# A change to a kernel

A Trainium2 kernel in raw Bass. Each change is traced through the code before it is run; then its result is given, and at the end why.

## The kernel

This version passes the check below. Parts that the changes do not touch are left out, as marked.

~~~python
from contextlib import ExitStack, contextmanager
import concourse.bass as bass
from concourse import mybir
P = 128
BATCH, SEQ, D = 16, 64, 256
TOK = BATCH * SEQ
NT = TOK // P
KC = D // P
BANK = 512
EPS_LN = 1e-5
ALU = mybir.AluOpType
ACT = mybir.ActivationFunctionType
AX = mybir.AxisListType
F32 = mybir.dt.float32
BF16 = mybir.dt.bfloat16
# ... lines 16 to 23 stand in the diff
    def take(self, *dims, rows=P, dt=F32):
        n = 1
        for d in dims:
            n *= d
        words = (n + 1) // 2 if dt == BF16 else n
        assert self.at + words <= self.cols, (self.at, words, self.cols)
        ap = self.tensor[0:rows, self.at:self.at + words]
        self.at += words
# ... lines 32 to 38 left out
    def clear(self):
        self.at = 0
class Named:
    pass
class Kit:
    @contextmanager
    def stage(self, *names):
        nc = self.nc
        self.serial += 1
        named = {n: nc.alloc_semaphore(f"{n}_{self.serial}") for n in names}
        if self.former:
            nc.clear_and_free_semaphores(self.former)
        self.former = list(named.values())
        with nc.Block() as block:
            yield block, named
class Chain:
    def __init__(self, eng, sem):
        self.eng, self.sem, self.n = eng, sem, 0
    def step(self, ins):
        self.n += 1
        ins.then_inc(self.sem, 1)
        self.eng.wait_ge(self.sem, self.n)
    def add(self, ins):
        self.n += 1
        ins.then_inc(self.sem, 1)
    def settle(self):
        self.eng.wait_ge(self.sem, self.n)
def bc(ap, dim, n):
    lst = [list(p) for p in ap.ap]
    lst.insert(dim, [0, n])
    return bass.AP(tensor=ap.tensor, offset=ap.offset, ap=lst)
# ... lines 70 to 74 left out
        def _(sp):
            sp.dma_start(k.x, k.dram["x"].rearrange("b t d -> (b t) d").rearrange("(j p) d -> p j d", p=P)).then_inc(s["x_in"], 16)
            sp.dma_start(causal, k.dram["const_causal"]).then_inc(s["causal_in"], 16)
            sp.dma_start(k.rev, k.dram["const_rev"]).then_inc(s["x_in"], 16)
            sp.wait_ge(s["x_in"], 32)
        @block.vector
        def _(dve):
            nc.vector.memset(k.eps, EPS_LN).then_inc(s["halves"], 1)
            dve.wait_ge(s["causal_in"], 16)
            nc.vector.tensor_copy(k.causal, causal).then_inc(s["halves"], 1)
            dve.wait_ge(s["ident"], 1)
            nc.vector.tensor_copy(k.ident16, k.ident).then_inc(s["halves"], 1)
        @block.gpsimd
        def _(pool):
            nc.gpsimd.memset(k.ident, 0.0).then_inc(s["zeroed"], 1)
            pool.wait_ge(s["zeroed"], 1)
            nc.gpsimd.affine_select(out=k.ident, in_=k.ident, compare_op=ALU.not_equal, fill=1.0, base=0,
                                    pattern=[[-1, P]], channel_multiplier=1).then_inc(s["ident"], 1)
def layernorm(k, eps=EPS_LN):
    nc, x, h, hT, ps = k.nc, k.x, k.h, k.hT, k.ps
    stats, mv, std, rstd = k.nstats, k.nmv, k.nstd, k.nrstd
    with k.stage("stats", "aggr", "veps", "std", "rstd", "normed", "turned", "hT") as (block, s):
# ... lines 97 to 112 left out
        def _(pe):
            for j in range(NT):
                pe.wait_ge(s["normed"], j + 1)
                for c in range(KC):
                    at = (j % 4) * P
                    last = nc.tensor.transpose(ps[:, (j // 4) * KC + c, at:at + P], h[:, j, c * P:(c + 1) * P], k.ident)
                last.then_inc(s["turned"], 1)
        @block.scalar
        def _(act):
            act.wait_ge(s["veps"], 1)
            nc.scalar.activation(std, std, ACT.Sqrt).then_inc(s["std"], 1)
            for half in range(2):
                act.wait_ge(s["turned"], 4 * half + 4)
                for c in range(KC):
                    nc.scalar.copy(hT[:, c, half * BANK:(half + 1) * BANK], ps[:, half * KC + c, :]).then_inc(s["hT"], 1)
NORM_SEMS = ("n_stats", "n_aggr", "n_std", "n_rstd", "n_shift", "n_normed", "n_turned", "n_hT")
def norm_front(k, s, dve, i):
    nc = k.nc
    for j in (2 * i, 2 * i + 1):
        nc.vector.bn_stats(k.nstats[:, j, :], k.x[:, j, :]).then_inc(s["n_stats"], 1)
    for j in (2 * i, 2 * i + 1):
        dve.wait_ge(s["n_stats"], j + 1)
        nc.vector.bn_aggr(k.nmv[:, j, :], k.nstats[:, j, :]).then_inc(s["n_aggr"], 1)
def norm_back(k, s, dve, i):
    nc = k.nc
    pair = slice(2 * i, 2 * i + 2)
    dve.wait_ge(s["n_std"], i + 1)
    nc.vector.reciprocal(k.nrstd[:, pair], k.nstd[:, pair]).then_inc(s["n_rstd"], 1)
    dve.wait_ge(s["n_rstd"], i + 1)
    nc.vector.scalar_tensor_tensor(k.nshift[:, pair], k.nmv[:, pair, 0], -1.0, k.nrstd[:, pair], ALU.mult, ALU.mult).then_inc(s["n_shift"], 1)
def norm_root(k, s, act, i):
    nc = k.nc
    act.wait_ge(s["n_aggr"], 2 * i + 2)
    nc.scalar.activation(k.nstd[:, 2 * i:2 * i + 2], k.nmv[:, 2 * i:2 * i + 2, 1], ACT.Sqrt, bias=k.eps).then_inc(s["n_std"], 1)
def norm_scale(k, s, act, i):
    nc = k.nc
    act.wait_ge(s["n_shift"], i + 1)
    for j in (2 * i, 2 * i + 1):
        nc.scalar.activation(k.h[:, j, :], k.x[:, j, :], ACT.Identity, bias=k.nshift[:, j:j + 1],
                             scale=k.nrstd[:, j:j + 1]).then_inc(s["n_normed"], 1)
def norm_turn(k, s, pe, i, banks):
# ... lines 154 to 156 left out
    for jj in range(2):
        pe.wait_ge(s["n_normed"], 2 * i + jj + 1)
# ... lines 159 to 162 left out
def norm_copy(k, s, act, i, banks):
    nc = k.nc
    act.wait_ge(s["n_turned"], i + 1)
    nc.scalar.copy(k.hT[:, :, 2 * i * P:(2 * i + 2) * P],
                   k.ps[:, banks[i % 2], :].rearrange("p (c t) -> p c t", c=KC)).then_inc(s["n_hT"], 1)
def norm_scalar_part(k, s, act, banks):
    for i in range(NT // 2):
        norm_root(k, s, act, i)
        if i:
            norm_scale(k, s, act, i - 1)
        if i >= 2:
            norm_copy(k, s, act, i - 2, banks)
    norm_scale(k, s, act, NT // 2 - 1)
    norm_copy(k, s, act, NT // 2 - 2, banks)
    norm_copy(k, s, act, NT // 2 - 1, banks)
def load_L1_attn(k, w, sem):
    d, eng = k.dram, k.nc.sync
    w.wab = w.region.take(KC, P)
    w.wout = w.region.take(D, rows=64)
    w.bias = w.region.take(2, rows=64)
    w.bout = w.region.take(D)
    eng.dma_start(w.wab, d["L1_attn_WabT"].rearrange("(c p) s -> p c s", p=P)).then_inc(sem, 16)
    eng.dma_start(w.wout, d["L1_attn_WoutT"]).then_inc(sem, 16)
    eng.dma_start(w.bias, d["L1_attn_bab"]).then_inc(sem, 16)
    eng.dma_start(w.bout, row_on_all(d["L1_attn_bout"])).then_inc(sem, 16)
# ... lines 188 to 250 stand in the diff
    w.krep = w.region.take(2, 2, NT, SEQ)
    w.vt = w.region.take(BATCH, GQA_KV * GQA_D)
    w.gmask = w.region.take(2 * GQA_G)
    n, cols = 4, NT * SEQ
    for row in range(4):
        src = d["ctxK"][row]
        eng.dma_start(w.krep[32 * row:32 * row + 32, :, :, :, :].rearrange("p c i j t -> p (c i) (j t)"),
                      bass.AP(tensor=src.tensor, offset=src.offset, ap=[[0, GQA_G], [n * cols, GQA_D], [cols, n], [1, cols]])).then_inc(sem, 16)
    for half in range(2):
# ... lines 260 to 262 left out
def stage_gqa(k, w):
    nc, ps, x = k.nc, k.ps, k.x
# ... lines 265 to 279 left out
    with k.stage("hzero", "hd", "spread", "vzero", "vones", "vals", "scored", "maxed", "centred", "expd", "turned", "copied",
# ... lines 281 to 345 left out
        def _(act):
            def queries(u):
# ... lines 348 to 350 left out
                for b in range(2):
                    ins = nc.scalar.copy(hd[64 * b:64 * b + 64, u % 3, :, b * SEQ:(b + 1) * SEQ],
# ... lines 353 to 384 left out
        def _(dve):
# ... lines 386 to 394 left out
            def finish(u):
# ... lines 396 to 406 left out
                xv = x[:, j, :].rearrange("p (c f) -> p c f", c=2)[:, :, 64 * ip:64 * ip + 64]
# ... lines 408 to 425 left out
NH, DH = 16, 64
class Latent:
    def __init__(self, room, more, kk, kvt, pm, turned_room):
        self.kk = kk
        self.kvt = kvt
        self.pm = pm
# ... lines 432 to 440 left out
def attend(k, block, s, t, key_rows, q_of, q_hooks, scale, causal=None, turn_banks=(2, 3)):
    nc, ps, x = k.nc, k.ps, k.x
    @block.tensor
    def _(pe):
        def scores(h):
# ... lines 446 to 452 left out
            for b in range(BATCH):
                tok, at = b * SEQ, (b // 2) * SEQ
                last = nc.tensor.matmul(ps[64 * (b % 2):64 * (b % 2) + 64, 4 + hh, at:at + SEQ],
                                        q_of(h)[:, tok:tok + SEQ], t.kk[r0:r1, tok:tok + SEQ],
                                        start=causal is None, stop=True, skip_group_check=causal is not None,
                                        tile_position=(r0, 64 * (b % 2)))
# ... lines 459 to 468 left out
        def weigh(u):
# ... lines 470 to 472 left out
            for n in range(8):
                jp, b = divmod(n, 2)
# ... lines 475 to 504 left out
    def _(act):
        def copy_context(u, hh):
            act.wait_ge(s["pv"], u + 1)
            for jj in range(2):
                dst = t.ctxT[64 * hh:64 * hh + 64, u, :].rearrange("p (a j b q) -> p a j b q", j=2, b=2, q=SEQ)[:, :, jj]
                src = ps[64 * jj:64 * jj + 64, 6:8, :].rearrange("p c (a b e q) -> p (c a) b e q", a=2, b=2, e=2)[:, :, :, hh]
                nc.scalar.copy(dst, src).then_inc(s["ctx"], 1)
        for h in range(NH + 7):
# ... lines 513 to 519 left out
            if 4 <= h < NH + 4:
# ... lines 521 to 524 left out
                nc.scalar.copy(t.pT[:, (g // 2) % 2, g % 2, :, :].rearrange("p a b -> p (a b)"), ps[:, turn_banks[g % 2], :]).then_inc(s["copied"], 1)
# ... lines 526 to 536 left out
    def _(dve):
# ... lines 538 to 567 left out
        for i in range(NT // 2):
            dve.wait_ge(s["out"], i + 1)
            xv = x[:, 2 * i:2 * i + 2, :].rearrange("p a b -> p (a b)")
            nc.vector.tensor_tensor(xv, xv, ps[:, (0, 1, 4, 5)[i], :], ALU.add).then_inc(s["added"], 1)
            dve.wait_ge(s["added"], i + 1)
            norm_front(k, s, dve, i)
            norm_back(k, s, dve, i)
# ... lines 575 to 581 stand in the diff
    w.kckv = r.take(NH, DH)
    w.wo = r.take(NH, D)
    w.raw = r.take(8, DH)
    w.rope = r.take(2, DH)
    eng.dma_start(w.wq, d[L + "Wq"].rearrange("(h p) d -> p h d", p=P)).then_inc(sem, 16)
    n = 16
    if L == "L1_xattn_":
        w.kcqT = r.take(NH, 2, P, rows=96)
        eng.dma_start(w.kcqT, d[L + "kcqT"].rearrange("h (a q) p -> q h a p", a=2)).then_inc(sem, 16)
    else:
        w.kcq = r.take(NH, 192)
        eng.dma_start(w.table, d["const_rope192"]).then_inc(sem, 16)
        n = 32
        eng.dma_start(w.kcq, d[L + "w_kc_q"].rearrange("h p q -> p h q")).then_inc(sem, 16)
    for hh in range(2):
        rows = slice(64 * hh, 64 * hh + 64)
        eng.dma_start(w.qr[rows, :, :], d[L + "qrT"].rearrange("(a e) r q -> e r a q", e=2)[hh]).then_inc(sem, 16)
        eng.dma_start(w.kr[rows, :, :], d[L + "krT"].rearrange("(a e) r q -> e r a q", e=2)[hh]).then_inc(sem, 16)
        for jp in range(4):
            b0 = 4 * jp + 2 * hh
            eng.dma_start(w.raw[rows, 2 * jp:2 * jp + 2, :], d["ctx_512"][b0:b0 + 2].rearrange("b t d -> t b d")).then_inc(sem, 16)
    eng.dma_start(w.kckv, d[L + "w_kc_kv"].rearrange("h p q -> p h q")).then_inc(sem, 16)
# ... lines 604 to 616 stand in the diff
            def first_products(g):
                if g >= 2:
                    pe.wait_ge(s["c1s"], g - 1)
                for a in range(2):
                    for i in range(4):
                        h = 4 * g + i
                        r = slice(64 * (h % 2), 64 * (h % 2) + 64)
# ... lines 624 to 626 left out
                last.then_inc(s["c1"], 1)
            def output_products(g):
                if g:
                    pe.wait_ge(s["pms"], g)
                for i in range(4):
                    h = 4 * g + i
                    last = nc.tensor.matmul(ps[64 * (h % 2):64 * (h % 2) + 64, 2, (i // 2) * D:(i // 2 + 1) * D],
                                            w.kckv[:, h, :], w.wo[:, h, :], start=True, stop=True,
                                            tile_position=(0, 64 * (h % 2)))
                last.then_inc(s["pm"], 1)
# ... lines 637 to 675 stand in the diff
                last = nc.tensor.transpose(ps[:, 6 + n // 4, (n % 4) * P:(n % 4 + 1) * P],
                                           kvd[:, n, :, :].rearrange("p a d -> p (a d)"), k.ident)
            last.then_inc(s["kkT"], 1)
# ... lines 679 to 688 stand in the diff
                act.wait_ge(s["c1"], g + 1)
                cv = c1[:, :, 4 * g:4 * g + 4, :].rearrange("p a (i e) d -> p e a i d", e=2)
                for e in range(2):
                    ins = nc.scalar.copy(cv[:, e], ps[0:96, 5 * (g % 2) + e, 0:256].rearrange("p (a i d) -> p a i d", a=2, i=2))
# ... lines 693 to 702 stand in the diff
            cos, sin = bc(w.rope[:, 0, :], 1, 8), w.rope[:, 1, :]
            for e in range(2):
                o, i = slice(32 * e, 32 * e + 32), slice(32 - 32 * e, 64 - 32 * e)
                nc.vector.tensor_tensor(tmp[:, :, o], w.raw[:, :, i], bc(sin[:, o], 1, 8), ALU.mult).then_inc(s["rope"], 1)
            dve.wait_ge(s["rope"], 2)
            nc.vector.tensor_tensor(w.raw, w.raw, cos, ALU.mult).then_inc(s["rope"], 1)
            dve.wait_ge(s["rope"], 3)
            nc.vector.tensor_tensor(w.raw, w.raw, tmp, ALU.add).then_inc(s["rope"], 1)
            dve.wait_ge(s["rope"], 4)
            nc.vector.tensor_copy(kvd, bc(w.raw, 2, 2)).then_inc(s["dup"], 1)
            dve.wait_ge(s["vzero"], 1)
# ... lines 714 to 747 stand in the diff
    with k.stage(*CORE_SEMS) as (block, s):
        def pe_q(pe, h):
            u, half = divmod(h, 2)
            if u >= 1:
                pe.wait_ge(s["q_ready"], 2 * u - 1 + half)
            for c in range(KC):
                last = nc.tensor.matmul(ps[:, half, :], nf[:, c, 2 * u:2 * u + 2, :].rearrange("p h d -> p (h d)"),
                                        k.hT[:, c, half * BANK:(half + 1) * BANK], start=c == 0, stop=c == KC - 1)
            last.then_inc(s["q_proj"], 1)
        def act_q(act, h):
# ... lines 758 to 761 left out
            nc.scalar.copy(qb[:, u % 2, half * BANK:(half + 1) * BANK], ps[:, half, :]).then_inc(s["q_ready"], 1)
# ... lines 763 to 767 left out
def stage_L2_xattn(k, w):
    nc, ps = k.nc, k.ps
    k.work.clear()
    qf = k.work.take(KC, NH, 192)
    pm = k.work.take(NH // 2, D)
    kk = k.work.take(TOK)
    kvt = k.work.take(8, 2, DH)
# ... lines 775 to 781 stand in the diff
    ro = w.region.take(2, 2, BANK, rows=96)
    sn = k.h.rearrange("p j d -> p (j d)")[0:96, 0:2 * BANK].rearrange("p (a t) -> p a t", a=2)
    swapped = ps[0:96, 0:2, :].rearrange("p a (b t) -> p a b t", t=SEQ)
    swapped = bass.AP(tensor=swapped.tensor, offset=swapped.offset + BANK,
                      ap=[list(swapped.ap[0]), [-BANK, 2]] + [list(e) for e in swapped.ap[2:]])
    with k.stage("cosed", "sined", "roped", *CORE_SEMS) as (block, s):
# ... lines 788 to 809 left out
        def dve_q(dve, v):
# ... lines 811 to 814 left out
            nc.vector.tensor_tensor(rv, ps[0:96, 0:2, :].rearrange("p a (b t) -> p a b t", t=SEQ),
                                    bc(w.table[:, 0, :, :], 2, 8), ALU.mult).then_inc(s["cosed"], 1)
            if v:
                dve.wait_ge(s["roped"], v)
            nc.vector.tensor_tensor(sn.rearrange("p a (b t) -> p a b t", t=SEQ), swapped,
                                    bc(w.table[:, 1, :, :], 2, 8), ALU.mult).then_inc(s["sined"], 1)
        def copy_q(act, v):
# ... lines 822 to 826 left out
            nc.scalar.copy(qb[r, (h // 2) % 2, half * BANK:(half + 1) * BANK], ps[r, 2, :]).then_inc(s["q_ready"], 1)
# ... lines 828 to 831 left out
        def _(pool):
            for v in range(2 * NH):
                pool.wait_ge(s["cosed"], v + 1)
                pool.wait_ge(s["sined"], v + 1)
                nc.gpsimd.tensor_tensor(ro[:, v % 2, :, :], ro[:, v % 2, :, :], sn, ALU.add).then_inc(s["roped"], 1)
# ... lines 837 to 847 left out
    w.mark = r.at
# ... lines 849 to 851 left out
    w.wo = r.take(NH, D)
    w.rope = k.fixed.take(2, DH)
# ... lines 854 to 869 left out
def stage_L3_attn(k, w):
    nc, ps = k.nc, k.ps
    k.work.clear()
    EPS = 1e-6
    pm = k.work.take(NH // 2, D)
    kk = k.work.take(TOK)
    kvt = k.work.take(8, 2, DH)
# ... lines 877 to 884 left out
    kr = qb[:, 2, :].rearrange("p (a d) -> p a d", d=DH)
    with k.stage("lat", "sq", "mean", "std", "rstd", "qn", "km", "kvn", "kra", "krb") as (block, s):
        @block.tensor
        def _(pe):
            pe.wait_ge(w.sem, w.loaded)
            for j in range(NT):
                for c in range(KC):
                    last = nc.tensor.matmul(ps[:, j, 0:384], k.hT[:, c, j * P:(j + 1) * P], w.all[:, c, :],
                                            start=c == 0, stop=c == KC - 1)
                last.then_inc(s["lat"], 1)
# ... lines 895 to 925 left out
    with k.stage("vzero", "t_qn", "t_km", "c_qn", "c_km", "c_lat", "t_kv", "nope", "noped", "pm", "pms", "kvs") as (block, s):
# ... lines 927 to 958 left out
        def _(pool):
            nc.gpsimd.memset(kvt, 0.0).then_inc(s["vzero"], 1)
        @block.scalar
        def _(act):
            for g in range(4):
                act.wait_ge(s["pm"], g + 1)
                nc.scalar.copy(pm[:, 2 * g:2 * g + 2, :].rearrange("p a d -> p (a d)"), ps[:, 7, :]).then_inc(s["pms"], 1)
        @block.vector
        def _(dve):
            for g in range(2):
                dve.wait_ge(s["t_qn"], g + 1)
                for a in range(2):
                    ins = nc.vector.tensor_scalar(qnT[:, a, g * BANK:(g + 1) * BANK], ps[0:96, 2 * g + a, :], w.qw[:, a:a + 1], None,
# ... lines 972 to 975 left out
                for jp in range(2):
                    ins = nc.vector.tensor_copy(
# ... lines 978 to 989 left out
    w.region.at = w.mark
# ... lines 991 to 1024 left out
        def _(pool):
            for v in range(2 * NH):
                q = qb[hi, (v // 2) % 3, (v % 2) * BANK:(v % 2 + 1) * BANK]
                pool.wait_ge(s["q_top"], v + 1)
                pool.wait_ge(s["cosed"], v + 1)
                pool.wait_ge(s["sined"], 2 * v + 2)
                nc.gpsimd.tensor_tensor(q, q, sn[hi, v % 2, :], ALU.add).then_inc(s["q_ready"], 1)
# ... lines 1032 to 1038 left out
def pick_first(k, chain, vals, f, sel, picked=None):
# ... lines 1040 to 1078 left out
    nc, ps, x, E = k.nc, k.ps, k.x, 8
# ... lines 1080 to 1142 left out
        def _(pool):
            for q in range(2 * E):
                pool.wait_ge(s["w_top"], q + 1)
                nc.gpsimd.tensor_tensor(w_rest[:, q % 2], half_weights(q), w_top[:, q % 2], ALU.subtract).then_inc(s["w_rest"], 1)
# ... lines 1147 to 1223 left out
    nc, ps, x, E = k.nc, k.ps, k.x, 8
# ... lines 1225 to 1279 left out
        def _(pool):
            for q in range(2 * E):
                pool.wait_ge(s["w_top"], 2 * q + 2)
                for i, t in enumerate(half_weights(q)):
                    nc.gpsimd.tensor_tensor(w_rest[:, q % 2, i], t, w_top[:, q % 2, i], ALU.subtract).then_inc(s["w_rest"], 1)
# ... lines 1285 to 1385 left out
BLOCKS = (TOK - 32) // P + 32
def stage_L2_ffn(k, w):
    nc, ps, x, h, E = k.nc, k.ps, k.x, k.h, 32
    MAGIC = 1.5 * 2 ** 23
    GROUP, LOADS, STORES, TURNED, WEIGHTS = 3, 4, 3, 3, 4
# ... lines 1391 to 1397 left out
    before, every = r.take(P, dt=BF16), r.take(P, dt=BF16)
# ... lines 1399 to 1403 left out
    table = r.take(BLOCKS, dt=I32)
# ... lines 1405 to 1413 left out
        loaded = lambda g: (s[f"slots{g % LOADS}"], 16 * (g // LOADS + 1))
# ... lines 1415 to 1539 left out
            nc.vector.tensor_scalar(table[row], passed[row], E - 1.0, float(KC * D), ALU.min, ALU.mult).then_inc(s["table"], 1)
# ... lines 1541 to 1567 left out
    nc, ps, x, E, R = k.nc, k.ps, k.x, 8, 64
# ... lines 1569 to 1604 left out
        def _(act):
            act.wait_ge(s["shifted"], 1)
            nc.scalar.activation(pr, pr, ACT.Exp).then_inc(s["exps"], 1)
            for j in range(NT):
                act.wait_ge(s["turned"], j + 1)
                if j >= 2:
                    act.wait_ge(s["y"], j - 1)
                nc.scalar.copy(lowT[:, j % 2, :], ps[:, 2 + j % 2, :]).then_inc(s["copied"], 1)
# ... lines 1613 to 1633 left out
    w.bias = r.take(3, KC)
# ... lines 1635 to 1638 left out
    eng.dma_start(w.bias, d[p + "bias"]).then_inc(sem, 16)
# ... lines 1640 to 1643 left out
    nc, ps, x = k.nc, k.ps, k.x
# ... lines 1645 to 1654 left out
        def _(pe):
            pe.wait_ge(w.sem, w.loaded)
            for i, t in enumerate((w.q, w.k)):
                for m in range(2):
                    for half in range(2):
                        for c in range(KC):
                            last = nc.tensor.matmul(ps[:, 4 * i + 2 * m + half, :], t[:, c, m * P:(m + 1) * P],
                                                    k.hT[:, c, half * BANK:(half + 1) * BANK], start=c == 0, stop=c == KC - 1)
                    last.then_inc(s["qk"], 1)
        @block.gpsimd
        def _(pool):
            pool.wait_ge(w.sem, w.loaded)
            nc.gpsimd.tensor_tensor(x, x, bc(w.bo, 1, NT), ALU.add).then_inc(s["xb"], 1)
        @block.vector
        def _(dve):
            dve.wait_ge(w.sem, w.loaded)
            for g in range(2):
                nc.vector.tensor_scalar(bk[:, g, :], w.bias[:, 1, :], w.pmask[:, g:g + 1], None, ALU.mult).then_inc(s["bk"], 1)
            for m in range(2):
                dve.wait_ge(s["qk"], m + 1)
                nc.vector.tensor_scalar(qT[:, m, :], ps[:, 2 * m:2 * m + 2, :].rearrange("p a b -> p (a b)"), w.bias[:, 0, m:m + 1], None,
                                        ALU.add).then_inc(s["copied"], 1)
        @block.scalar
        def _(act):
            act.wait_ge(w.sem, w.loaded)
            act.wait_ge(s["bk"], 2)
            for m in range(2):
                act.wait_ge(s["qk"], m + 3)
                for g in range(2):
                    nc.scalar.activation(kexp[:, m, g, :], ps[:, 4 + 2 * m:6 + 2 * m, :].rearrange("p a b -> p (a b)"), ACT.Identity,
                                         bias=bk[:, g, m:m + 1], scale=w.pmask[:, g:g + 1]).then_inc(s["copied"], 1)
# ... lines 1686 to 1689 left out
        def _(sp):
            sp.wait_ge(s["blank"], 1)
            sp.dma_start(k.sorted_in.rearrange("(b p) d -> p b d", p=P), bc(blank, 1, BLOCKS)).then_inc(s["cleared"], 16)
            sp.wait_ge(s["cleared"], 16)
# ... lines 1694 to 1757 left out
        def _(pool):
            nc.gpsimd.memset(vblk, 0.0).then_inc(s["vzero"], 1)
            nc.gpsimd.memset(blank, 0.0).then_inc(s["blank"], 1)
# ... lines 1761 to 1832 left out
    w.rows = r.take(2, NH0)
# ... lines 1834 to 1847 left out
    for half in range(2):
# ... lines 1849 to 1853 left out
def stage_L0_attn(k, w):
    nc, ps, x = k.nc, k.ps, k.x
# ... lines 1856 to 1861 left out
    mark = k.work.at, r.at
# ... lines 1863 to 1867 left out
    dst = lambda n: qk[:, n, :] if n < 4 else vf[:, n - 4, :]
# ... lines 1869 to 1922 left out
    with k.stage("z", "az", "e", "ln", "ea", "g", "sq", "ss", "lns", "rinv", "unit", "vT", "vc", "wn") as (block, s):
# ... lines 1924 to 1940 left out
        def _(pool):
            nc.gpsimd.tensor_tensor(gate.rearrange("p j (h d) -> p (j h) d", d=DV0), gate.rearrange("p j (h d) -> p (j h) d", d=DV0),
                                    bc(w.norm, 1, NT * NH0), ALU.mult).then_inc(s["wn"], 1)
        @block.scalar
        def _(act):
# ... lines 1946 to 1951 left out
            for n in (0, 2):
                for m in (n, n + 1):
# ... lines 1954 to 1956 left out
                    nc.scalar.activation(rinv[:, m % 2, :], ps[0:96, 2 * (m % 2):2 * (m % 2) + 2, :].rearrange("p a b -> p (a b)"), ACT.Ln,
                                         bias=1e-6).then_inc(s["lns"], 1)
# ... lines 1959 to 1988 left out
    k.work.at, r.at = mark
    ot = k.hT.rearrange("p c t -> p (c t)")
    o_tm = k.work.take(NT, 384)
    spare = Region(k.h.rearrange("p j d -> p (j d)"), NT * D)
# ... lines 1993 to 2008 left out
    with k.stage(*names) as (block, s):
# ... lines 2010 to 2018 left out
        def _(pe):
# ... lines 2020 to 2027 left out
            def products(h, q, bank):
                n, rows = h // 3, slice(32 * (h % 3), 32 * (h % 3) + 32)
                for j in range(NT):
                    for half, own in enumerate(halves):
                        last = nc.tensor.matmul(ps[own, bank, j * SEQ:(j + 1) * SEQ], qk[rows, 2 + n, tokens(j, half)],
                                                qk[rows, q + n, tokens(j, half)], start=True, stop=True,
                                                tile_position=(32 * (h % 3), SEQ * half))
# ... lines 2035 to 2077 left out
            def solve(h):
                pe.wait_ge(s["R"], nth(h, 5, 5))
                for j in range(NT):
                    for half, own in enumerate(halves):
                        last = nc.tensor.matmul(ps[own, 3 * (h % 2), j * DV0:(j + 1) * DV0], Rm[h % 4][own, j, :],
                                                vt[own, j, h * DV0:(h + 1) * DV0], start=True, stop=True,
                                                tile_position=(SEQ * half, SEQ * half))
# ... lines 2085 to 2253 left out
    r.at = mark[1]
    k.work.at = mark[0] + NT * 384
# ... lines 2256 to 2258 left out
    with k.stage("sq", "ss", "eps", "std", "rstd", "on", "og", "turned", "copied", "y", "added",
# ... lines 2260 to 2310 left out
        def _(pe):
# ... lines 2312 to 2324 left out
                    for c in range(3):
                        last = nc.tensor.matmul(ps[:, 4 + i % 4, 0:D], oT[:, i, c, :], w.o[:, c, :], start=c == 0, stop=c == 2)
                    last.then_inc(s["y"], 1)
            for i in range(NT // 2):
                norm_turn(k, s, pe, i, (0, 1))
def no_load(k, w, sem):
# ... lines 2331 to 2350 stand in the diff
        k.x = fixed.take(NT, D)
        k.h = fixed.take(NT, D)
        k.hT = fixed.take(KC, TOK)
        k.ident = fixed.take(P)
        k.ident16 = fixed.take(P, dt=BF16)
        k.rev = fixed.take(32)
        k.causal = fixed.take(NT * SEQ, dt=BF16)
        k.nstats, k.nmv = fixed.take(NT, 6), fixed.take(NT, 2)
        k.nstd, k.nrstd, k.nshift, k.eps = fixed.take(NT), fixed.take(NT), fixed.take(NT), fixed.take(1)
        k.sorted_in, k.sorted_out = (nc.dram_tensor(n, (BLOCKS * P, D), F32).ap() for n in ("sorted_in", "sorted_out"))
        stored = nc.alloc_semaphore("stored")
        constants(k)
        loads = {}
# ... lines 2364 to 2370 stand in the diff
        start_loads(0)
        for n, layer in enumerate(STAGES):
            start_loads(n + 1)
            rounded = ROUNDED_COLS.get(layer, 0)
            with ExitStack() as room:
                k.work = Region(room.enter_context(nc.sbuf_tensor(f"work_{n}", [P, work_cols - rounded], F32)), work_cols - rounded)
# ... lines 2377 to 2383 left out
            def _(sp):
                sp.dma_start(out.rearrange("b t d -> (b t) d").rearrange("(j p) d -> p j d", p=P), k.x).then_inc(stored, 16)
                sp.wait_ge(stored, 16)
def lay_out(inputs):
# ... lines 2388 to 2393 left out
    def rope(dim, repeat):
# ... lines 2395 to 2445 left out
    for L in ("L1_xattn_", "L2_xattn_"):
# ... lines 2447 to 2479 left out
~~~

## The check

Each version is built for the chip and then run in the instruction-level simulator with its race detector on. The run must end, and the outputs must be finite and agree with the reference within bounds. A version can fail by a data race, a semaphore race, a deadlock, NaN or inf, wrong values, a read of memory that it has not written, or a refusal by the build. The simulator fills memory that was never written with NaN and refuses most reads of bytes that still belong to an earlier tile.

## Change 1, to the kernel above

~~~diff
--- before.py
+++ after.py
@@ -16,8 +16,8 @@
 F32R = mybir.dt.float32r
 U32 = mybir.dt.uint32
 I32 = mybir.dt.int32
-W_COLS = 16384
-STAGES = list(range(12))
+W_COLS = (16256, 16776)
+STAGES = list(range(11))
 class Region:
     def __init__(self, tensor, cols):
         self.tensor, self.cols, self.at = tensor, cols, 0
@@ -188,63 +188,6 @@
     return 64
 def row_on_all(ap, n=P):
     return bass.AP(tensor=ap.tensor, offset=ap.offset, ap=[[0, n]] + [list(p) for p in ap.ap])
-def stage_L1_attn(k, w):
-    nc, ps = k.nc, k.ps
-    k.work.clear()
-    a = k.work.take(TOK, rows=64)
-    b = k.work.take(TOK, rows=64)
-    hs = k.work.take(TOK, rows=64)
-    S = 64
-    with k.stage("proj", "tanh", "cut", "scan", "out", "hb", "xh", "xs", *NORM_SEMS) as (block, s):
-        @block.tensor
-        def _(pe):
-            pe.wait_ge(w.sem, w.loaded)
-            for g in range(2):
-                for half in range(2):
-                    for c in range(KC):
-                        last = nc.tensor.matmul(ps[0:S, 2 * g + half, :], w.wab[:, c, g * S:(g + 1) * S],
-                                                k.hT[:, c, half * BANK:(half + 1) * BANK], start=c == 0, stop=c == KC - 1)
-                last.then_inc(s["proj"], 1)
-            pe.wait_ge(s["scan"], 1)
-            for j in range(NT):
-                last = nc.tensor.matmul(ps[:, 4 + j // 2, (j % 2) * D:(j % 2 + 1) * D], hs[:, j * P:(j + 1) * P],
-                                        w.wout, start=True, stop=True)
-                if j % 2:
-                    last.then_inc(s["out"], 1)
-            for i in range(NT // 2):
-                norm_turn(k, s, pe, i, (0, 1))
-        @block.scalar
-        def _(act):
-            act.wait_ge(w.sem, w.loaded)
-            for g, dst in enumerate((a, b)):
-                act.wait_ge(s["proj"], g + 1)
-                nc.scalar.activation(dst, ps[0:S, 2 * g:2 * g + 2, :].rearrange("p a b -> p (a b)"), ACT.Tanh,
-                                     bias=w.bias[:, g:g + 1]).then_inc(s["tanh"], 1)
-            norm_scalar_part(k, s, act, (0, 1))
-        @block.gpsimd
-        def _(pool):
-            pool.wait_ge(w.sem, w.loaded)
-            nc.gpsimd.tensor_tensor(k.h, k.h, bc(w.bout, 1, NT), ALU.add).then_inc(s["hb"], 1)
-            pool.wait_ge(s["hb"], 1)
-            nc.gpsimd.tensor_tensor(k.x, k.x, k.h, ALU.add).then_inc(s["xh"], 1)
-        @block.vector
-        def _(dve):
-            dve.wait_ge(s["tanh"], 1)
-            nc.vector.memset(a.rearrange("p (b t) -> p b t", t=SEQ)[:, :, 0:1], 0.0).then_inc(s["cut"], 1)
-            dve.wait_ge(s["cut"], 1)
-            dve.wait_ge(s["tanh"], 2)
-            nc.vector.tensor_tensor_scan(hs, a, b, 0.0, ALU.mult, ALU.add).then_inc(s["scan"], 1)
-            dve.wait_ge(s["xh"], 1)
-            for i in range(NT // 2):
-                dve.wait_ge(s["out"], i + 1)
-                nc.vector.tensor_tensor(k.x[:, 2 * i:2 * i + 2, :].rearrange("p a b -> p (a b)"),
-                                        k.x[:, 2 * i:2 * i + 2, :].rearrange("p a b -> p (a b)"), ps[:, 4 + i, :],
-                                        ALU.add).then_inc(s["xs"], 1)
-                dve.wait_ge(s["xs"], i + 1)
-                norm_front(k, s, dve, i)
-                if i:
-                    norm_back(k, s, dve, i - 1)
-            norm_back(k, s, dve, NT // 2 - 1)
 GQA_KV, GQA_G, GQA_D = 8, 4, 8
 def load_gqa(k, w, sem):
     d, eng = k.dram, k.nc.sync
@@ -575,7 +518,8 @@
 def load_latent_cross(k, w, sem, L):
     d, eng = k.dram, k.nc.sync
     r = w.region
-    w.table = r.take(2, 2, SEQ, rows=96)
+    if L == "L2_xattn_":
+        w.table = r.take(2, 2, SEQ, rows=96)
     w.wq = r.take(NH, D)
     w.qr = r.take(NH // 2, 192)
     w.kr = r.take(NH // 2, DH)
@@ -604,13 +548,12 @@
     eng.dma_start(w.wo, d[L + "WoT"].rearrange("(h p) d -> p h d", p=P)).then_inc(sem, 16)
     eng.dma_start(w.rope, d["const_rope64"]).then_inc(sem, 16)
     return 16 * (1 + 12 + 3) + n
-def fold_cross(k, w, t, c1, nf, qf):
+def fold_cross(k, w, t, c1, qf):
     nc, ps = k.nc, k.ps
     spare = Region(k.h.rearrange("p j d -> p (j d)"), NT * D)
     kvd = spare.take(8, 2, DH)
     tmp = spare.take(8, DH)
-    c2 = spare.take(4, DH)
-    with k.stage("vzero", "vals", "c1", "c1s", "c2", "c2s", "nf", "nfs", "pm", "pms", "qf", "qfs", "rope", "dup", "kkT", "kks") as (block, s):
+    with k.stage("vzero", "vals", "c1", "c1s", "pm", "pms", "qf", "qfs", "rope", "dup", "kkT", "kks") as (block, s):
         @block.tensor
         def _(pe):
             pe.wait_ge(w.sem, w.loaded)
@@ -637,39 +580,17 @@
             first_products(0)
             output_products(0)
             for g in range(4):
-                if nf is not None:
-                    if g < 3:
-                        first_products(g + 1)
-                    pe.wait_ge(s["c1s"], g + 1)
-                    if g:
-                        pe.wait_ge(s["c2s"], g)
-                    for i in range(4):
-                        for a in range(2):
-                            last = nc.tensor.matmul(ps[:, 3, i * DH:(i + 1) * DH], w.kcqT[:, 4 * g + i, a, :],
-                                                    c1[:, a, 4 * g + i, :], start=a == 0, stop=a == 1)
-                    last.then_inc(s["c2"], 1)
-                    if g < 3:
-                        output_products(g + 1)
-                    pe.wait_ge(s["c2s"], g + 1)
-                    if g:
-                        pe.wait_ge(s["nfs"], g)
-                    for i in range(4):
-                        for c in range(KC):
-                            last = nc.tensor.matmul(ps[:, 4, (c * 4 + i) * DH:(c * 4 + i + 1) * DH],
-                                                    w.wq[:, 4 * g + i, c * P:(c + 1) * P], c2[:, i, :], start=True, stop=True)
-                    last.then_inc(s["nf"], 1)
-                else:
-                    for i in range(4):
-                        h = 4 * g + i
-                        if h >= 2:
-                            pe.wait_ge(s["qfs"], h - 1)
-                        for c in range(KC):
-                            last = nc.tensor.matmul(ps[:, 3 + h % 2, c * 192:(c + 1) * 192],
-                                                    w.wq[:, h, c * P:(c + 1) * P], w.kcq[:, h, :], start=True, stop=True)
-                        last.then_inc(s["qf"], 1)
-                    if g < 3:
-                        first_products(g + 1)
-                        output_products(g + 1)
+                for i in range(4):
+                    h = 4 * g + i
+                    if h >= 2:
+                        pe.wait_ge(s["qfs"], h - 1)
+                    for c in range(KC):
+                        last = nc.tensor.matmul(ps[:, 3 + h % 2, c * 192:(c + 1) * 192],
+                                                w.wq[:, h, c * P:(c + 1) * P], w.kcq[:, h, :], start=True, stop=True)
+                    last.then_inc(s["qf"], 1)
+                if g < 3:
+                    first_products(g + 1)
+                    output_products(g + 1)
             pe.wait_ge(s["c1s"], 4)
             pe.wait_ge(s["dup"], 1)
             for n in range(8):
@@ -679,10 +600,6 @@
         @block.gpsimd
         def _(pool):
             nc.gpsimd.memset(t.kvt, 0.0).then_inc(s["vzero"], 1)
-        def copy_folded(act, g):
-            act.wait_ge(s["nf"], g + 1)
-            nc.scalar.copy(nf[:, :, 4 * g:4 * g + 4, :].rearrange("p c h d -> p c (h d)"),
-                           ps[:, 4, :].rearrange("p (c f) -> p c f", c=2)).then_inc(s["nfs"], 1)
         @block.scalar
         def _(act):
             for g in range(4):
@@ -693,10 +610,6 @@
                 ins.then_inc(s["c1s"], 1)
                 act.wait_ge(s["pm"], g + 1)
                 nc.scalar.copy(t.pm[:, 2 * g:2 * g + 2, :].rearrange("p a d -> p (a d)"), ps[:, 2, :]).then_inc(s["pms"], 1)
-                if nf is not None and g:
-                    copy_folded(act, g - 1)
-            if nf is not None:
-                copy_folded(act, 3)
         @block.vector
         def _(dve):
             dve.wait_ge(w.sem, w.loaded)
@@ -714,34 +627,220 @@
             for jj in range(2):
                 rows = slice(64 * jj, 64 * jj + 64)
                 nc.vector.tensor_copy(t.kvt[rows, :, jj, :], w.raw[rows, :, :]).then_inc(s["vals"], 1)
-            if nf is not None:
-                for g in range(4):
-                    dve.wait_ge(s["c2"], g + 1)
-                    if g:
-                        dve.wait_ge(s["nf"], g)
-                    nc.vector.tensor_copy(c2, ps[:, 3, 0:256].rearrange("p (i d) -> p i d", d=DH)).then_inc(s["c2s"], 1)
-            else:
-                for h in range(NH):
-                    dve.wait_ge(s["qf"], h + 1)
-                    nc.vector.tensor_copy(qf[:, :, h, :], ps[:, 3 + h % 2, 0:384].rearrange("p (c q) -> p c q", c=2)).then_inc(s["qfs"], 1)
+            for h in range(NH):
+                dve.wait_ge(s["qf"], h + 1)
+                nc.vector.tensor_copy(qf[:, :, h, :], ps[:, 3 + h % 2, 0:384].rearrange("p (c q) -> p c q", c=2)).then_inc(s["qfs"], 1)
             dve.wait_ge(s["kkT"], 1)
             kkv = t.kk.rearrange("p (a j b t) -> p a b j t", a=4, j=2, b=2)
             for jp in range(4):
                 at = (jp % 2) * 256
                 nc.vector.tensor_copy(kkv[:, jp], ps[:, 6 + jp // 2, at:at + 256].rearrange("p (b j t) -> p b j t", b=2, j=2)).then_inc(s["kks"], 1)
-def stage_L1_xattn(k, w):
+def stage_L1_both(k, w):
     nc, ps = k.nc, k.ps
     k.work.clear()
     nf = k.work.take(KC, NH, DH)
     pm = k.work.take(NH // 2, D)
     kk = k.work.take(TOK)
     kvt = k.work.take(8, 2, DH)
-    mark = k.work.at
-    c1 = k.work.take(2, NH, DH, rows=96)
-    f = Named()
-    f.pm, f.kk, f.kvt = pm, kk, kvt
-    fold_cross(k, w, f, c1, nf, None)
-    k.work.at = mark
+    a = k.work.take(TOK, rows=64)
+    b = k.work.take(TOK, rows=64)
+    hs = k.work.take(TOK, rows=64)
+    c1 = k.work.take(2, 2, 4, DH, rows=96)
+    c2 = k.work.take(2, 4, DH)
+    tmp = k.work.take(8, DH)
+    S = 64
+    turned_in = (5, 6)
+    with k.stage("proj", "tanh", "cut", "scan", "out", "hb", "xh", "xs", "vzero", "vals", "c1", "c1s", "c2", "c2s", "nf", "nfs",
+                 "pm", "pms", "rope", "kkT", "kks", *NORM_SEMS) as (block, s):
+        @block.tensor
+        def _(pe):
+            def gates(g):
+                for half in range(2):
+                    for c in range(KC):
+                        last = nc.tensor.matmul(ps[0:S, 2 * g + half, :], w.wab[:, c, g * S:(g + 1) * S],
+                                                k.hT[:, c, half * BANK:(half + 1) * BANK], start=c == 0, stop=c == KC - 1)
+                last.then_inc(s["proj"], 1)
+            def turned_keys():
+                pe.wait_ge(s["rope"], 4)
+                for n in range(8):
+                    for half in range(2):
+                        last = nc.tensor.matmul(ps[64 * half:64 * half + 64, 6 + n // 4, (n % 4) * P:(n % 4 + 1) * P],
+                                                w.raw[:, n, :], k.ident, start=True, stop=True, tile_position=(0, 64 * half))
+                last.then_inc(s["kkT"], 1)
+            def first_products(g):
+                if g >= 2:
+                    pe.wait_ge(s["c1s"], g - 1)
+                for half in range(2):
+                    for i in range(4):
+                        h = 4 * g + i
+                        r = slice(64 * (h % 2), 64 * (h % 2) + 64)
+                        at = 256 * (g % 2) + (2 * half + i // 2) * DH
+                        last = nc.tensor.matmul(ps[0:96, h % 2, at:at + DH], w.qr[r, h // 2, half * 96:(half + 1) * 96],
+                                                w.kr[r, h // 2, :], start=True, stop=True, tile_position=(64 * (h % 2), 0))
+                last.then_inc(s["c1"], 1)
+            def second_products(g):
+                pe.wait_ge(s["c1s"], g + 1)
+                if g >= 2:
+                    pe.wait_ge(s["c2s"], g - 1)
+                for i in range(4):
+                    at = 256 * (g % 2) + i * DH
+                    for half in range(2):
+                        last = nc.tensor.matmul(ps[:, 3, at:at + DH], w.kcqT[:, 4 * g + i, half, :], c1[:, g % 2, half, i, :],
+                                                start=half == 0, stop=half == 1)
+                last.then_inc(s["c2"], 1)
+            def query_products(g):
+                pe.wait_ge(s["c2s"], g + 1)
+                if g >= 2:
+                    pe.wait_ge(s["nfs"], g - 1)
+                for i in range(4):
+                    for c in range(KC):
+                        at = (c * 4 + i) * DH
+                        last = nc.tensor.matmul(ps[:, (4, 7)[g % 2], at:at + DH], w.wq[:, 4 * g + i, c * P:(c + 1) * P],
+                                                c2[:, g % 2, i, :], start=True, stop=True)
+                last.then_inc(s["nf"], 1)
+            def output_products(g):
+                if g:
+                    pe.wait_ge(s["pms"], g)
+                for i in range(4):
+                    h = 4 * g + i
+                    last = nc.tensor.matmul(ps[64 * (h % 2):64 * (h % 2) + 64, 2, (i // 2) * D:(i // 2 + 1) * D],
+                                            w.kckv[:, h, :], w.wo[:, h, :], start=True, stop=True,
+                                            tile_position=(0, 64 * (h % 2)))
+                last.then_inc(s["pm"], 1)
+            pe.wait_ge(w.sem, w.loaded)
+            gates(0)
+            gates(1)
+            turned_keys()
+            pe.wait_ge(s["tanh"], 1)
+            first_products(0)
+            first_products(1)
+            pe.wait_ge(s["scan"], 1)
+            for j in range(NT):
+                if j == 4:
+                    pe.wait_ge(s["kks"], 4)
+                last = nc.tensor.matmul(ps[:, 4 + j // 2, (j % 2) * D:(j % 2 + 1) * D], hs[:, j * P:(j + 1) * P],
+                                        w.wout, start=True, stop=True)
+                if j % 2:
+                    last.then_inc(s["out"], 1)
+            output_products(0)
+            second_products(0)
+            pe.wait_ge(s["xs"], 2)
+            norm_turn(k, s, pe, 0, turned_in)
+            first_products(2)
+            query_products(0)
+            pe.wait_ge(s["xs"], 3)
+            norm_turn(k, s, pe, 1, turned_in)
+            output_products(1)
+            second_products(1)
+            norm_turn(k, s, pe, 2, turned_in)
+            first_products(3)
+            pe.wait_ge(s["xs"], 4)
+            query_products(1)
+            norm_turn(k, s, pe, 3, turned_in)
+            for g in range(2, 4):
+                output_products(g)
+                second_products(g)
+                query_products(g)
+        @block.scalar
+        def _(act):
+            def copy_first(g):
+                act.wait_ge(s["c1"], g + 1)
+                if g >= 2:
+                    act.wait_ge(s["c2"], g - 1)
+                cv = c1[:, g % 2, :, :, :].rearrange("p a (i e) d -> p e a i d", e=2)
+                at = 256 * (g % 2)
+                for e in range(2):
+                    ins = nc.scalar.copy(cv[:, e], ps[0:96, e, at:at + 256].rearrange("p (a i d) -> p a i d", a=2, i=2))
+                ins.then_inc(s["c1s"], 1)
+            def copy_output(g):
+                act.wait_ge(s["pm"], g + 1)
+                nc.scalar.copy(pm[:, 2 * g:2 * g + 2, :].rearrange("p a d -> p (a d)"), ps[:, 2, :]).then_inc(s["pms"], 1)
+            def copy_queries(g):
+                act.wait_ge(s["nf"], g + 1)
+                nc.scalar.copy(nf[:, :, 4 * g:4 * g + 4, :].rearrange("p c h d -> p c (h d)"),
+                               ps[:, (4, 7)[g % 2], :].rearrange("p (c f) -> p c f", c=2)).then_inc(s["nfs"], 1)
+            act.wait_ge(w.sem, w.loaded)
+            for g, dst in enumerate((a, b)):
+                act.wait_ge(s["proj"], g + 1)
+                nc.scalar.activation(dst, ps[0:S, 2 * g:2 * g + 2, :].rearrange("p a b -> p (a b)"), ACT.Tanh,
+                                     bias=w.bias[:, g:g + 1]).then_inc(s["tanh"], 1)
+            copy_first(0)
+            copy_first(1)
+            norm_root(k, s, act, 0)
+            copy_output(0)
+            norm_root(k, s, act, 1)
+            norm_scale(k, s, act, 0)
+            norm_copy(k, s, act, 0, turned_in)
+            copy_first(2)
+            norm_root(k, s, act, 2)
+            norm_scale(k, s, act, 1)
+            copy_queries(0)
+            norm_copy(k, s, act, 1, turned_in)
+            copy_output(1)
+            norm_root(k, s, act, 3)
+            norm_scale(k, s, act, 2)
+            norm_copy(k, s, act, 2, turned_in)
+            copy_first(3)
+            copy_queries(1)
+            norm_scale(k, s, act, 3)
+            norm_copy(k, s, act, 3, turned_in)
+            copy_output(2)
+            copy_queries(2)
+            copy_output(3)
+            copy_queries(3)
+        @block.gpsimd
+        def _(pool):
+            nc.gpsimd.memset(kvt, 0.0).then_inc(s["vzero"], 1)
+            pool.wait_ge(w.sem, w.loaded)
+            nc.gpsimd.tensor_tensor(k.h, k.h, bc(w.bout, 1, NT), ALU.add).then_inc(s["hb"], 1)
+            pool.wait_ge(s["hb"], 1)
+            nc.gpsimd.tensor_tensor(k.x, k.x, k.h, ALU.add).then_inc(s["xh"], 1)
+        @block.vector
+        def _(dve):
+            def copy_second(g):
+                dve.wait_ge(s["c2"], g + 1)
+                if g >= 2:
+                    dve.wait_ge(s["nf"], g - 1)
+                at = 256 * (g % 2)
+                nc.vector.tensor_copy(c2[:, g % 2, :, :], ps[:, 3, at:at + 256].rearrange("p (i d) -> p i d", d=DH)).then_inc(s["c2s"], 1)
+            dve.wait_ge(w.sem, w.loaded)
+            cos, sin = bc(w.rope[:, 0, :], 1, 8), w.rope[:, 1, :]
+            for e in range(2):
+                o, i = slice(32 * e, 32 * e + 32), slice(32 - 32 * e, 64 - 32 * e)
+                nc.vector.tensor_tensor(tmp[:, :, o], w.raw[:, :, i], bc(sin[:, o], 1, 8), ALU.mult).then_inc(s["rope"], 1)
+            dve.wait_ge(s["rope"], 2)
+            nc.vector.tensor_tensor(w.raw, w.raw, cos, ALU.mult).then_inc(s["rope"], 1)
+            dve.wait_ge(s["rope"], 3)
+            nc.vector.tensor_tensor(w.raw, w.raw, tmp, ALU.add).then_inc(s["rope"], 1)
+            dve.wait_ge(s["rope"], 4)
+            dve.wait_ge(s["vzero"], 1)
+            for jj in range(2):
+                rows = slice(64 * jj, 64 * jj + 64)
+                nc.vector.tensor_copy(kvt[rows, :, jj, :], w.raw[rows, :, :]).then_inc(s["vals"], 1)
+            dve.wait_ge(s["tanh"], 1)
+            nc.vector.memset(a.rearrange("p (b t) -> p b t", t=SEQ)[:, :, 0:1], 0.0).then_inc(s["cut"], 1)
+            dve.wait_ge(s["cut"], 1)
+            dve.wait_ge(s["tanh"], 2)
+            nc.vector.tensor_tensor_scan(hs, a, b, 0.0, ALU.mult, ALU.add).then_inc(s["scan"], 1)
+            dve.wait_ge(s["kkT"], 1)
+            kkv = kk.rearrange("p (a j b t) -> p a b j t", a=4, j=2, b=2)
+            for jp in range(4):
+                at = (jp % 2) * 256
+                nc.vector.tensor_copy(kkv[:, jp], ps[:, 6 + jp // 2, at:at + 256].rearrange("p (b j t) -> p b j t", b=2, j=2)).then_inc(s["kks"], 1)
+            dve.wait_ge(s["xh"], 1)
+            for i in range(NT // 2):
+                dve.wait_ge(s["out"], i + 1)
+                xv = k.x[:, 2 * i:2 * i + 2, :].rearrange("p a b -> p (a b)")
+                nc.vector.tensor_tensor(xv, xv, ps[:, 4 + i, :], ALU.add).then_inc(s["xs"], 1)
+                dve.wait_ge(s["xs"], i + 1)
+                norm_front(k, s, dve, i)
+                if i:
+                    norm_back(k, s, dve, i - 1)
+                if i in (1, 3):
+                    copy_second(i // 2)
+            norm_back(k, s, dve, NT // 2 - 1)
+            copy_second(2)
+            copy_second(3)
     w.region.clear()
     t = Latent(w.region, w.region, kk, kvt, pm, w.region)
     qb = w.region.take(2, TOK)
@@ -775,7 +874,7 @@
     c1 = k.work.take(2, NH, DH, rows=96)
     f = Named()
     f.pm, f.kk, f.kvt = pm, kk, kvt
-    fold_cross(k, w, f, c1, None, qf)
+    fold_cross(k, w, f, c1, qf)
     w.region.at = 2 * 2 * SEQ
     t = Latent(w.region, w.region, kk, kvt, pm, w.region)
     qb = w.region.take(2, TOK)
@@ -2331,20 +2430,19 @@
     return 0
 SUBLAYERS = [
     (load_L0_attn, stage_L0_attn), (load_gqa, stage_gqa), (load_L0_ffn, stage_L0_ffn),
-    (load_L1_attn, stage_L1_attn),
-    (lambda k, w, sem: load_latent_cross(k, w, sem, "L1_xattn_"), stage_L1_xattn), (load_L1_ffn, stage_L1_ffn),
+    (lambda k, w, sem: load_L1_attn(k, w, sem) + load_latent_cross(k, w, sem, "L1_xattn_"), stage_L1_both), (load_L1_ffn, stage_L1_ffn),
     (load_L2_attn, stage_L2_attn), (lambda k, w, sem: load_latent_cross(k, w, sem, "L2_xattn_"), stage_L2_xattn), (load_L2_ffn, stage_L2_ffn),
     (load_L3_attn, stage_L3_attn), (load_gqa, stage_gqa), (load_L3_ffn, stage_L3_ffn),
 ]
-ROUNDED_COLS = {2: 5120, 5: 6144}
+ROUNDED_COLS = {2: 5120, 4: 6144}
 def decoder(nc, dram, out):
     with ExitStack() as ctx:
         k = Kit()
         k.nc, k.dram, k.serial, k.former = nc, dram, 0, []
-        total, fixed_cols = 53200, 7904
+        total, fixed_cols = 53200, 7872
         arena = ctx.enter_context(nc.sbuf_tensor("fixed", [P, fixed_cols], F32))
-        wreg = [ctx.enter_context(nc.sbuf_tensor(f"weights{i}", [P, W_COLS], F32)) for i in range(2)]
-        work_cols = total - fixed_cols - 2 * W_COLS
+        wreg = [ctx.enter_context(nc.sbuf_tensor(f"weights{i}", [P, W_COLS[i]], F32)) for i in range(2)]
+        work_cols = total - fixed_cols - sum(W_COLS)
         k.ps = ctx.enter_context(nc.psum_tensor("ps", [P, 8, BANK], F32))
         fixed = Region(arena, fixed_cols)
         k.fixed = fixed
@@ -2364,7 +2462,7 @@
         def start_loads(n):
             if n < len(STAGES):
                 w = Named()
-                w.region = Region(wreg[n % 2], W_COLS)
+                w.region = Region(wreg[n % 2], W_COLS[n % 2])
                 w.sem = nc.alloc_semaphore(f"weights_of_{STAGES[n]}")
                 w.loaded = SUBLAYERS[STAGES[n]][0](k, w, w.sem)
                 loads[n] = w
~~~

### Trace

1. The hunks in order.
 - Constants: `W_COLS = (16256, 16776)`, and `STAGES` has 11 entries.
 - `stage_L1_attn` is deleted.
 - `load_latent_cross`: `w.table` is taken only for L2.
 - `fold_cross`: the `nf` path, `c2` and four semaphores are dropped.
 - New `stage_L1_both`: PSUM banks 0 to 7, work buffers a, b, hs, c1, c2, tmp, and 21 semaphores plus NORM_SEMS.
 - `stage_L2_xattn` call: one argument fewer.
 - `SUBLAYERS` has one merged entry, and `ROUNDED_COLS` key 5 becomes 4.
 - Arena: `fixed_cols` 7872, per-buffer weight widths, `start_loads` width.

2. Space. The total stays at 53200 columns, 212800 bytes, against about 208 KiB. Work is 53200-7872-33032 = 12296; before it was 53200-7904-32768 = 12528. Fixed takes: x 2048, h 2048, hT 2048, ident 128, ident16 64, rev 32, causal 256, nstats 48, nmv 16, and 8+8+8+1 = 25, giving 6713. L3's `w.rope = k.fixed.take(2, DH)` adds 128, giving 6841. Other fixed takes are in unprinted lines; 7872 leaves 1031, and the cut is 32.

3. Merged weights at index 3, hence buffer 1, width 16776. L1_attn: 256+256+2+256 = 770. Latent: wq 4096, qr 8*192 = 1536, kr 512, kckv 1024, wo 4096, raw 512, rope 128, kcqT 16*2*128 = 4096, sum 16000. Together 16770, which fits 16776. For L2_xattn at index 6, buffer 0: table 256, the 11904 common columns, kcq 3072, total 15232 within 16256.
 Parity of the others: index 0 to 2 unchanged; L1_ffn was index 5 (buffer 1, 16384) and is now 4 (buffer 0, 16256). L2_attn goes to buffer 1, L2_ffn to 1, L3_attn to 0, gqa at 9 to 1, L3_ffn to 0. Gqa at index 1 sits in buffer 1. Sizes of the ffn loads are unprinted; the chosen widths look computed.

4. Work in the merged stage. nf 2*16*64 = 2048, pm 2048, kk 1024, kvt 1024, a, b, hs 3072, c1 2*2*4*64 = 1024, c2 512, tmp 512. Sum 11264, within 12296. `ROUNDED_COLS` 4 is L1_ffn, so index 3 gets the full area.

5. Load count. L1_attn issues 4 DMAs and, with L1_xattn, returns its unprinted count, plus 16*(1+12+3)+16 = 272. Latent DMAs for L1: wq, kcqT, 12 in the loop, kckv, wo, rope: 1+1+12+3 = 17, or 272. The printed body of `load_L1_attn` shows four DMAs of 16, and the kept tail line `return 64` agrees. The sum 336 is met only when all have landed.

6. Start of PE. Gates 0 and 1 write banks 0,1 and 2,3, rows 0 to 63. `turned_keys` waits `rope` 4, then writes banks 6,7. Its matmul is `w.raw[:, n, :]` stationary [128,64] and ident [128,128] moving: output raw^T on 64 rows, at column tile 0 and 64. This duplicates d on both halves, as the old kvd transpose did. Each group starts and stops, so a cleared bank bit does no harm. DVE copies raw after rope 4 and before tanh: reads only.
 `first_products(0)` waits `tanh` 1, so Tanh of a (banks 0,1) has finished reading. It writes banks 0,1, rows 0 to 95. Tanh 2 reads banks 2,3; no conflict.

7. `first_products(1)` writes columns 256 to 511 of banks 0,1 while ACT could run `copy_first(0)` on banks 0,1, columns 0 to 255. Does anything order these? `copy_first(0)` waits `c1` >= 1 only. PE goes on from group 0 to `first_products(1)` with no wait, since `if g >= 2` skips it. So ACT can read bank 0 while PE writes bank 0 in the same quadrants. ACT reaches `copy_first(0)` after Tanh 2, roughly 1024 elements, over a microsecond; group 1 is 8 matmuls of 64 columns, fp32. Timing probably separates them, but no semaphore does. The Trainium skill's PSUM page says same bank and quadrant collide even at disjoint columns. Whether the simulator's detector works by bytes or by bank is the question. Similar existing patterns: the old code alternated `5 * (g % 2) + e` banks, i.e. whole banks for each group. That is a sign that banks were kept separate, while the new code uses halves of a bank.

8. The passing kernel's own same-bank overlaps test this. In the old `fold_cross`, bank 3 in the nf path: `c2s` g waited before group g+1, so serialised. In `output_products`, bank 2 waits `pms`. `nc.vector.tensor_copy(c2, ...)` is ordered. In the old L1_attn, banks 4+j//2 signal per whole bank. In `layernorm` copies follow `turned` 4 or 8, each bank complete. So the passing code keeps one engine on a bank throughout the printed lines.

9. Bank 3 in the new stage: `second_products(1)` waits `c1s` 2 and nothing of `c2s`. DVE `copy_second(0)` runs at i == 1, waiting `c2` >= 1, and reads bank 3 columns 0 to 255. PE order: second_products(0), wait `xs` 2, norm_turn 0, first_products(2), query_products(0), which waits `c2s` 1. Then second_products(1) is ordered after copy_second(0). For g=2: waits `c2s` 1; copy_second(1) at i == 3 reads columns 256 to 511, and query_products(1) waits `c2s` 2 before second_products(2). Query_products(2) precedes second_products(3). Bank 3 closes.

10. Banks 0,1 for groups 2 and 3. `first_products(2)` waits `c1s` 1, that is copy_first(0) done. Is copy_first(1), reading columns 256 to 511 of banks 0,1, done? Between stand `norm_turn(0)`, which waits `n_normed` 1 and 2, from ACT's `norm_scale(0)`, issued after copy_first(1). ACT is strict FIFO and a semaphore fires on completion of a later instruction, so the copies have completed. `first_products(3)` follows norm_turn(2), waiting `n_normed` 6 from norm_scale(2), issued after copy_first(2). Those orders hold. Thus only the first pair, groups 0 and 1, is loose.

11. The loose pair more closely. ACT: Tanh b, [64,1024] from PSUM, starts once `proj` 2, right after Tanh a, then copy_first(0). PE proceeds upon `tanh` 1 to both groups: 16 matmuls. Tanh b lasts about 1024*0.83+186 ns, near 1.04 us. Group pair: 16 fp32 matmuls with N=64, a few passes each, perhaps 60 to 110 ns per matmul, 1 to 1.8 us. Group 1's last matmuls can therefore fall beside copy_first(0). If `turned_keys` is late (raw rope on DVE), Tanh a and b finish long before first_products(0), and then copy_first(0) certainly begins on `c1` 1 as group 1 is being written. DVE's rope: 8*32 twice, 512, 512 elements, about 2 us; gates are 8 matmuls of 512 fp32 columns, at several hundred ns or more. turned_keys then costs 16 matmuls, which exceeds both Tanhs. So PE reaches first_products(0) with `tanh` already 2, and ACT waits at `c1` 1: direct overlap on banks 0 and 1, quadrants 0 to 2.

12. Other places. norm banks (5,6): bank 6 first holds turned keys, released by `kks` 4 before j=4; out i=1 uses 5, i=2 uses 6, waits `xs` 2 before norm_turn 0 in bank 5, `xs` 3 before bank 6. Query bank 4 after xs 1, bank 7 after xs 4. Output bank 2 after `scan` (tanh 2). The `h` add on Pool precedes `xh`, hence norm_scale's writes. Scores `nf` group 2 waits `nfs` 1. No deadlock: norm_turn(2) needs norm_scale(2), which follows copy_output(1), fed by output_products(1) before it; copy_second(1) needs second_products(1), issued earlier.

13. Weighing. Spaces, counts and the remaining orders close. The open access is group 1's matmul writes to banks 0,1 beside ACT's read of the first group's columns there, with no semaphore between. By the Trainium skill this is a collision on the chip; a byte-level detector would let it through. Forecast: a PSUM bank conflict.

Verdict before the run: it fails with a data race (chance of passing: 42 in 100).

### Result

The version failed with a data race.

~~~text
PsumBankConflict: PSUM bank conflict (core 0): Activation READ(ps) and the earlier PE WRITE(ps) both use PSUM bank 0, partitions 0-31, and nothing orders them: the earlier instruction is PE instruction #2719 and engine Activation is only synchronized with PE instructions through #2712.
Prior Instruction I-5171 :  PE Matmult out=[dt.float32@ps_set+448:[[4096, 96], [1, 64]]] in=[dt.float32@weights1_set+6594:[[16776, 64], [1, 64]], dt.float32@weights1_set+5538:[[16776, 64], [1, 96]]] start_tensor_calc=True stop_tensor_calc=True tile_size=(64, 128) tile_position=(0, 0) 
Current Instruction I-5333 : ACT TensorCopy wait:S[c1_9]>=1 out=[dt.float32@work_3_set+9216:[[12296, 96], [128, 4], [1, 64]]] in=[dt.float32@ps_set:[[4096, 96], [1, 256]]] 
~~~

## Trying a fix

Step 7 found this. PE #2719 writes `ps+448`, bank 0, from `first_products(1)`; ACT reads columns 0 to 255 in `copy_first(0)` after `c1_9` >= 1, synchronized only through #2712. Every group shares banks 0 and 1, so group g needs `c1s` at g.

~~~diff
--- before.py
+++ after.py
@@ -669,6 +669,6 @@
                 last.then_inc(s["kkT"], 1)
             def first_products(g):
-                if g >= 2:
-                    pe.wait_ge(s["c1s"], g - 1)
+                if g:
+                    pe.wait_ge(s["c1s"], g)
                 for half in range(2):
                     for i in range(4):
~~~

Each group now starts after ACT has read the previous group from banks 0 and 1. `copy_first(0)` needs only `c1` 1, and the copies that groups 2 and 3 await stand before `norm_scale(0)` and `norm_scale(2)`, so no cycle arises. Bank 3 is held by `query_products`; banks 4 to 7 by `xs`, `kks` and `nfs`. No space or total changes. The remaining risk is a later fault that the early stop hid. Chance of passing: 88 in 100.

The patched version passed the check.

The passing run confirms that waiting for `c1s` g ends the conflict; it was not run on a chip. The patch cures the fault and gives up running group 1 beside `copy_first(0)`. For groups 2 and 3 it states an order that step 10 already found. The forecast's "banks 4 to 7 by `xs`, `kks` and `nfs`" is incomplete: turns 2 and 3 reuse banks 5 and 6 behind `n_normed` 5 and 7.

## Why change 1 failed

The rule comes from the message and the Trainium skill's PSUM page: two engines on one PSUM bank and the same 32-partition quadrant need an order, whatever the columns. Before the change, banks `5 * (g % 2) + e` kept neighbouring groups apart, so a wait two groups back was enough.

A chip is exposed too: by that page such accesses raise `PSUM_COLLISION`, mostly with wrong read data, if they overlap in time (not run).

The trace in hindsight. The forecast was right, by the right cause. Step 7 decided it, step 10 rightly narrowed it to groups 0 and 1, and step 11 argued that the overlap was likely.

False words: step 5, "its unprinted count". The count so called is that of `load_L1_attn`, and it is printed: `return 64`, the first line of the diff's second hunk, which step 5 itself quotes later. With `return 16 * (1 + 12 + 3) + n`, which for n = 16 gives 272, the sum 64 + 272 = 336 stands.

Step 7's "Timing probably separates them" was a guess that step 11 argued against; step 11's own durations were estimates and decided nothing the message needs. Its 186 ns for Tanh b is the term for immediate scale and bias; here the bias is the pointer operand `w.bias[:, g:g + 1]`, for which the term is about 280 ns, so that estimate should be about 1.13 us. Step 3's "widths look computed" rested on unprinted loads.

The result settles the doubt of steps 7 and 13: for two engines in PSUM the detector compares banks and partitions, not bytes. Recounted: 11264, 12296, 16770 and 15232 hold, and the message's offsets 9216, 5538 and 6594 agree. Step 9's clearing of bank 3 also recounts: `query_products` waits `c2s` before each next group, and the patched version passed with those lines unchanged.

To carry over. When a double buffer moves from two PSUM banks to two halves of one bank, check that the producer and the consumer of the previous group are ordered, by a wait of one on the other or through other waits, wherever both touch the same quadrant; a wait two groups back is not enough by itself.
